# A change to a kernel

A Trainium2 kernel in raw Bass. Each change is traced through the code before it is run; then its result is given, and at the end why.

## The inputs

The reference program's inputs, by name, type and shape:

~~~text
x: float32 [4, 512, 512]
ctx_2048: float32 [4, 512, 512]
mask_BxS2_bk0: bool [4, 512]
L0_attn_q_w: float32 [512, 512]
L0_attn_q_b: float32 [512]
L0_attn_kv_w: float32 [1024, 512]
L0_attn_kv_b: float32 [1024]
L0_attn_o_w: float32 [512, 512]
L0_xattn_gamma: float32 []
L0_ffn_w_gate: float32 [2048, 512]
L0_ffn_w_up: float32 [2048, 512]
L0_ffn_w_down: float32 [512, 2048]
L1_attn_Wqkv: float32 [512, 1536]
L1_attn_bqkv: float32 [1536]
L1_attn_Wo: float32 [512, 512]
L1_attn_bo: float32 [512]
L1_ffn_gate_up_packed: int32 [2816, 64]
L1_ffn_gate_up_scales: float16 [4, 2816]
L1_ffn_down_packed: int32 [512, 176]
L1_ffn_down_scales: float16 [11, 512]
~~~

## The kernel

This version passes the check below. Parts that the changes do not touch are left out, as marked.

~~~python
from contextlib import ExitStack
import concourse.bass as bass
import numpy as np
from concourse import mybir
F32 = mybir.dt.float32
F32R = mybir.dt.float32r
BF16 = mybir.dt.bfloat16
F16 = mybir.dt.float16
I32 = mybir.dt.int32
U32 = mybir.dt.uint32
U8 = mybir.dt.uint8
U16 = mybir.dt.uint16
# ... lines 13 to 16 left out
B, S, D = 4, 512, 512
NT = S // P
NF = D // P
LOWEST = -3.0e38
LN_EPS = 1e-5
# ... lines 22 to 43 stand in the diff
    return last
def split_matmuls(pe, bank, lhs, rhs, tiles, before=None):
    steps = [(a, c, k) for a, c in PASSES for k in range(tiles)]
# ... lines 47 to 51 left out
def wait_apart(eng, past, *waits):
    eng.wait_ge(past, 1)
    for sem, value in waits:
        eng.wait_ge(sem, value)
def there(b, t):
    return 0 <= b * NT + t < B * NT
def wait_tile(eng, sem, b, t, per=1, k=None):
    if there(b, t):
        eng.wait_ge(sem, (b * NT + t) * per + (per if k is None else k))
# ... lines 61 to 68 left out
class Norm:
    def __init__(self, m, X):
        self.X = X
        self.stats = m.sbuf("stats", [P, NT, 6])
        self.mean_var = m.sbuf("mean_var", [P, NT, 2])
        self.var = m.sbuf("var_eps", [P, NT])
        self.rstd = m.sbuf("rstd", [P, NT])
        self.power = m.sbuf("power", [P, NT])
        self.power_set, self.summed, self.measured, self.averaged, self.var_ready, self.rstd_ready, self.normed = (
            m.sem(n) for n in ("power_set", "summed", "measured", "averaged", "var_ready", "rstd_ready", "normed"))
# ... lines 79 to 85 left out
    def variance(self, dve, b):
        dve.wait_ge(self.averaged, (b + 1) * NT)
        dve.tensor_scalar(self.var[:], self.mean_var[:, :, 1], LN_EPS, None, ALU.add).then_inc(self.var_ready, 1)
    def scale(self, dve, b, tiles=range(NT)):
# ... lines 90 to 96 left out
class TileNorm:
    def __init__(self, m, X):
        self.X = X
        self.stats = m.sbuf("stats", [P, NT, 6])
        self.mean_var = m.sbuf("mean_var", [P, NT, 2])
        self.var = m.sbuf("var_eps", [P, NT])
        self.rstd = m.sbuf("rstd", [P, NT])
        self.power = m.sbuf("power", [P, 1])
        self.power_set, self.summed, self.measured, self.averaged, self.var_ready, self.rstd_ready, self.normed = (
            m.sem(n) for n in ("power_set", "summed", "measured", "averaged", "var_ready", "rstd_ready", "normed"))
# ... lines 107 to 110 left out
    def statistics(self, dve, b, t):
# ... lines 112 to 119 left out
        dve.tensor_scalar(self.var[:, i:i + 1], self.mean_var[:, i, 1:2], LN_EPS, None,
                          ALU.add).then_inc(self.var_ready, 1)
    def root(self, pool, b, t):
# ... lines 123 to 125 left out
        wait_tile(pool, self.var_ready, b, t)
        pool.tensor_tensor(self.rstd[:, i:i + 1], self.var[:, i:i + 1], self.power[:], ALU.pow).then_inc(self.rstd_ready, 1)
    def scale(self, dve, b, t):
# ... lines 129 to 132 left out
        dve.tensor_scalar(self.tile(b, t), self.tile(b, t), self.mean_var[:, i, 0:1], self.rstd[:, i:i + 1],
# ... lines 134 to 143 stand in the diff
        bias_turned = m.sbuf("bias_turned", [P, NQ])
# ... lines 145 to 149 left out
        xT = m.sbuf("xT", [P, 2, NF, S], F32R)
        rot = m.sbuf("rot", [P, 2, 2, S])
        qk = m.sbuf("qk", [P, 2, S])
# ... lines 153 to 159 left out
        norm = Norm(m, X)
# ... lines 161 to 189 left out
        def freed(kind, b, i):
            return {"qk": (qk_rotated, b * NQ + i + 1), "fold": (fold_low, i + 1), "bias": (bias_kept, 1),
                    "v": (v_biased, b * NT + i + 1), "scores": (probs_ready, b * NT + i + 1),
# ... lines 193 to 199 stand in the diff
                sp.dma_start(x_raw[0][:, f], rows(xT_in[0])[:, f]).then_inc(xt_loaded[f], 16)
            for tile, source in ((bias[:], qk_bias), (bias_turned[:], qk_bias_turned), (cosT[:], cos), (sinT[:], sin),
                                 (v_column[:], v_bias)):
                sp.dma_start(tile, source).then_inc(consts, 16)
            for c in range(NF):
                sp.dma_start(columns(w_raw[1], c), columns(rows(qk_wT[1]), c)).then_inc(k_loaded[c], 16)
            sp.dma_start(v_raw, rows(v_w)).then_inc(v_loaded, 16)
            sp.dma_start(o_raw, rows(o_wT)).then_inc(o_loaded, 16)
            def x_in_place(b):
                sp.dma_start(X[:, b], rows(x_in[b])).then_inc(x_loaded[b], 16)
            sp.wait_ge(w_low, NQ)
            for f in range(NF):
                sp.dma_start(xt[:, f], rows(xT_in[1])[:, f]).then_inc(xt_loaded[f], 16)
            x_in_place(0)
            sp.wait_ge(x_low, NF)
            x_in_place(3)
            sp.wait_ge(bias_ready, 1)
            x_in_place(1)
            x_in_place(2)
            for b in range(2, B):
                sp.wait_ge(x_low, b * NF)
                for f in range(NF):
                    sp.dma_start(xt[:, f], rows(xT_in[b])[:, f]).then_inc(xt_loaded[f], 16)
        @block.gpsimd
        def _(pool):
            def add(b, o):
                pool.wait_ge(qk_rotated, b * NQ + o + 1)
                if b * NQ + o >= 2:
                    pool.wait_ge(qk_high, b * NQ + o - 1)
                    pool.wait_ge(qk_low, b * NQ + o - 1)
                if b and o < 2:
                    pool.wait_ge(v_low, b * NT)
                pool.tensor_tensor(qk[:, o % 2], rot[:, o % 2, 0], rot[:, o % 2, 1], ALU.add).then_inc(qk_summed, 1)
            def low(b, o):
                pool.wait_ge(qk_high, b * NQ + o + 1)
                pool.tensor_tensor(qkT[:, 1, o], qk[:, o % 2], qkT[:, 0, o].bitcast(F32), ALU.subtract).then_inc(qk_low, 1)
            for b in range(B):
                for o in range(NQ):
                    add(b, o)
                    if o >= 1:
                        low(b, o - 1)
                    if b and o == 5:
                        norm.root(pool, b - 1)
                low(b, NQ - 1)
            norm.root(pool, B - 1)
        @block.scalar
        def _(act):
# ... lines 247 to 298 left out
        def _(dve):
# ... lines 300 to 379 left out
        def _(pe):
# ... lines 381 to 393 left out
            def turn(b, t):
# ... lines 395 to 397 left out
                transpose_tiles(pe, banks[t], probs[:, t].rearrange("p (s n) -> p s n", s=NT), ident).then_inc(p_turned, 1)
# ... lines 399 to 413 left out
            for b in range(B):
# ... lines 415 to 433 left out
                for t in range(NT):
# ... lines 435 to 446 stand in the diff
        self.sums2 = m.sbuf("sums2", [P, 3])
        self.mean = m.sbuf("mean", [P, 3])
        self.rate = m.sbuf("rate", [P, 3])
        self.ones = m.sbuf("ones", [P, P])
        self.loaded = [m.sem(f"loaded_{n}") for n in range(12)]
        self.ones_set, self.summed, self.totals, self.spread, self.measured, self.rated, self.shifted, self.clipped, self.kept = (
            m.sem(n) for n in ("ones_set", "summed", "totals", "spread", "measured", "rated", "shifted", "clipped", "kept"))
        raw = [self.raw[n // 4][:, n % 4] for n in range(8)]
        self.chunks = raw + [raw[n] for n in (2, 3, 6, 7)]
        halves = [raw[n].bitcast(BF16)[:, h * self.CHUNK:(h + 1) * self.CHUNK] for n in (0, 1, 4, 5) for h in range(2)]
        self.homes = [self.first[:]] + halves[:7]
# ... lines 458 to 483 left out
    def keep(self, act, n, home=None):
# ... lines 485 to 491 stand in the diff
    ALL = PAIRS * TILES
# ... lines 493 to 496 left out
    SHIFT_AT = ((14, 2), (14, 7), (15, 6), (16, 2))
# ... lines 498 to 504 stand in the diff
        cH = m.sbuf("cH", [P, 2, NH, D], F32R)
# ... lines 506 to 514 left out
        gamma = m.sbuf("gamma", [P, 1])
        gamma_eye = m.sbuf("gamma_eye", [P, P])
        norm = TileNorm(m, X)
# ... lines 518 to 531 left out
        def turned_tile(n):
# ... lines 533 to 541 stand in the diff
                if g >= 2:
                    sp.wait_ge(stacked, g - 1)
                for half in range(2):
                    for h in range(NH):
                        to, at = slice(64 * half, 64 * half + 64), slice(64 * h, 64 * h + 64)
                        sp.dma_start(xd[to, g % 2, h], X[at, b, pair, :]).then_inc(loaded[g % 2], 16)
                        sp.dma_start(cd[to, g % 2, h],
                                     ctx_in[b, pair * P + 64 * h:pair * P + 64 * h + 64]).then_inc(loaded[g % 2], 16)
                if pair == 1:
                    if b >= 2:
                        sp.wait_ge(o_ready, (b - 1) * NT)
                    sp.dma_start(cT[:, b % 2], rows(ctxT_in[b])).then_inc(cT_loaded[b % 2], 16)
                if FIRST_LOAD <= g < FIRST_LOAD + 8:
                    weights.load(sp, g - FIRST_LOAD, w_ternary)
            for n in (8, 9):
                sp.wait_ge(weights.kept, n - 5)
# ... lines 558 to 563 stand in the diff
                slot = g % 2
# ... lines 565 to 582 left out
            stack(0)
            stack(1)
            for g in range(PAIRS):
# ... lines 586 to 596 stand in the diff
                    act.wait_ge(neg_ready, n + 1)
                    if n >= 4:
                        act.wait_ge(p_turned, n - 3)
                    act.activation(probs[:, n % 4], banks[n % 3][:], ACT.Exp, bias=neg[:, g % 2, k:k + 1],
                                   accum_out=total[:, g % 2, k:k + 1]).then_inc(probs_ready, 1)
                t = n - LAG
                if 0 <= t < ALL and t % TILES in BY_ACT:
                    act.wait_ge(p_turned, t + 1)
                    if t // TILES >= 2:
                        act.wait_ge(o_ready, t // TILES - 1)
                    to, source = turned_tile(t)
                    act.activation(to, source, ACT.Copy).then_inc(kept_by_act, 1)
                if k == 0 and g >= 2:
                    j = g - 2
                    act.wait_ge(spread_ready, j + 1)
                    if j >= 2:
                        act.wait_ge(scaled, j - 1)
                    act.activation(spread[:, j % 2], banks[7][:], ACT.Copy).then_inc(spread_kept, 1)
                if k in (3, 5) and FIRST_SUM <= g < FIRST_SUM + 8:
                    weights.sum(act, g - FIRST_SUM, (3, 5).index(k))
                if (g, k) in KEEP_AT:
# ... lines 618 to 623 stand in the diff
            for n in range((PAIRS - 1) * TILES + 29):
# ... lines 625 to 658 left out
                if (g, k) in CLIP_AT:
# ... lines 660 to 665 stand in the diff
                if n < ALL:
# ... lines 667 to 681 left out
                if 0 <= t < ALL:
# ... lines 683 to 685 left out
                    transpose_tiles(pe, banks[3 + t % 2], probs[:, t % 4].rearrange("p (l q) -> p l q", l=NF),
                                    ident).then_inc(p_turned, 1)
                if g >= 1 and k in (4, 6):
# ... lines 689 to 701 left out
                    if f0 == 2:
# ... lines 703 to 709 left out
                        for qq in range(NF):
                            for hh in range(NH):
                                at = slice(DH * hh, DH * hh + DH)
# ... lines 713 to 719 stand in the diff
    TILES = B * NT
    EPS = 1e-5
# ... lines 722 to 728 stand in the diff
# ... lines 729 to 747 left out
        norm = TileNorm(m, X)
# ... lines 749 to 751 left out
        had_loaded, eye_ready = m.sem("had_loaded"), m.sem("eye_ready")
# ... lines 753 to 768 left out
        for t in range(-1, TILES + 4):
# ... lines 770 to 773 left out
            if tile(t + 1):
                order.append(("qT", t + 1, 0))
# ... lines 776 to 778 left out
# ... lines 779 to 802 stand in the diff
# ... lines 803 to 851 left out
            for t in range(-1, TILES + 4):
# ... lines 853 to 858 stand in the diff
# ... lines 859 to 953 left out
            for t in range(-1, TILES + 4):
# ... lines 955 to 960 stand in the diff
# ... lines 961 to 976 left out
            def step(t):
# ... lines 978 to 1013 left out
                if tile(t - 3):
# ... lines 1015 to 1019 left out
                    for g in range(2):
                        pe.wait_ge(yT_ready, 2 * (t - 3) + g + 1)
                        for a in range(8 * g, 8 * g + 8):
                            last = pe.matmul(banks[4][:], yT[:, a], w_down[:, a], start=a == 0, stop=a == NA - 1)
                    last.then_inc(down_ready, 1)
            pe.wait_ge(had_loaded, 16)
# ... lines 1026 to 1032 stand in the diff
    SCALE = DH ** -0.5
    MASKED = -10000.0
    TILE = (3, 3, 3, 3, 2, 2, 2, 2, 1, 1, 0)
    FIRST = (0, 1, 2, 3, 0, 1, 2, 3, 0, 2, 0)
    HEADS = (1, 1, 1, 1, 1, 1, 1, 1, 2, 2, 4)
# ... lines 1038 to 1048 left out
    PARTS = ((0, 1, 0), (0, 0, 1))
# ... lines 1050 to 1056 stand in the diff
        bias = m.sbuf("bias", [P, 2 * NF])
# ... lines 1058 to 1060 left out
        mask = m.sbuf("mask", [P, P], I32)
        lowest = m.sbuf("lowest", [P, 1])
        xT = m.sbuf("xT", [P, 2, NF, S], F32R)
        v = m.sbuf("v", [P, NT, D])
        qk = m.sbuf("qk", [P, 2, 2, S], F32R)
# ... lines 1066 to 1072 left out
        count = m.sbuf("count", [P, NT * GH])
# ... lines 1074 to 1080 left out
        norm = Norm(m, X)
        flat = pT[:].rearrange("p r h t -> p (r h t)")
        bo = spread[:]
# ... lines 1084 to 1092 left out
            m.sem(n) for n in ("w_high", "w_low", "wo_loaded", "consts", "masks", "scaled_bias", "bias_ready", "bias_kept"))
        x_turned, x_high, x_low, biased = (m.sem(n) for n in ("x_turned", "x_high", "x_low", "biased"))
        qk_ready, qk_high, qk_low, v_ready, v_kept, sums_ready, tails_kept = (
            m.sem(n) for n in ("qk_ready", "qk_high", "qk_low", "v_ready", "v_kept", "sums_ready", "tails_kept"))
        q_stacked, k_stacked = ([m.sem(f"{x}_stacked_{by}") for by in ("sync", "gpsimd")] for x in "qk")
        scores_ready, masked, tops_ready, neg_ready, probs_ready, p_turned, kept_by_act, kept_by_dve = (
            m.sem(n) for n in ("scores_ready", "masked", "tops_ready", "neg_ready", "probs_ready", "p_turned",
                               "kept_by_act", "kept_by_dve"))
        weights_ready, counted, wholed, inverted, spread_ready, spread_kept = (
# ... lines 1102 to 1127 left out
        def tile(n):
            G, k = divmod(n, STEPS)
            i, h, heads = TILE[k], FIRST[k], HEADS[k]
            width = (i + 1) * P
            view = banks[n % 3][:, 0:heads * width].rearrange("p (h s) -> p h s", h=heads)
            return view, i, h, heads, slice(i * GH + h, i * GH + h + heads)
        def stack(eng, G, j, by):
            to, stacked = ((qS, q_stacked), (kS, k_stacked))[j]
            eng.wait_ge(qk_low, 2 * G + j + 1)
            if G >= 2 and j == 0:
                eng.wait_ge(scores_ready, (G - 1) * STEPS)
            for c, part in enumerate(PARTS[j]):
# ... lines 1140 to 1148 stand in the diff
                    stack(sp, 0, 0, 0)
                    stack(sp, 0, 1, 0)
                sp.dma_start(raw(n), piece(rows(wqkv), w, c)).then_inc(w_loaded[n], 16)
            sp.dma_start(w_o[:], rows(wo)).then_inc(wo_loaded, 16)
            for to, source in ((v_column[:], v_bias), (bo, bo_row.to_broadcast([P, D])),
                               (step_in[:], later[:, :, 0:LATER]), (own, own_head[0:LATER])):
                sp.dma_start(to, source).then_inc(consts, 16)
            for G in range(1, GROUPS):
                stack(sp, G, 0, 0)
# ... lines 1158 to 1163 stand in the diff
# ... lines 1164 to 1169 left out
            pool.tensor_copy(mask[:], wT[:, 0:P]).then_inc(masks, 1)
            stack(pool, 0, 0, 1)
# ... lines 1172 to 1177 stand in the diff
                    stack(pool, G, 0, 1)
                    stack(pool, G, 1, 1)
# ... lines 1180 to 1183 left out
                        pool.tensor_tensor(X[:, b, t, :], X[:, b, t, :], o_bias[:], ALU.add).then_inc(biased, 1)
# ... lines 1185 to 1190 stand in the diff
                act.wait_ge(x_turned, b * NF + f + 1)
                act.activation(xT[:, 0, f], banks[bank][:], ACT.Copy).then_inc(x_high, 1)
            def high(G, j):
                act.wait_ge(qk_ready, 2 * G + j + 1)
                if G:
                    for copies in (q_stacked, k_stacked)[j]:
                        act.wait_ge(copies, COPIES * G)
                act.activation(qk[:, j, 0], banks[6][:], ACT.Identity,
# ... lines 1199 to 1223 left out
            def exps(n):
                G = n // STEPS
                view, i, h, heads, columns = tile(n)
# ... lines 1227 to 1245 left out
            for n in range(GROUPS * STEPS + 10):
# ... lines 1247 to 1265 left out
                if G >= 1 and k == 0:
# ... lines 1267 to 1272 stand in the diff
                dve.tensor_tensor(xT[:, 1, f], banks[bank][:], xT[:, 0, f].bitcast(F32), ALU.subtract).then_inc(x_low, 1)
            def low(G, j):
                dve.wait_ge(qk_high, 2 * G + j + 1)
                dve.scalar_tensor_tensor(out=qk[:, j, 1], in0=banks[6][:], scalar=bias[:, j * NF + G % NF:j * NF + G % NF + 1],
                                         in1=qk[:, j, 0].bitcast(F32), op0=ALU.add, op1=ALU.subtract).then_inc(qk_low, 1)
# ... lines 1278 to 1297 left out
            def tops(n):
                G, k = divmod(n, STEPS)
                view, i, h, heads, columns = tile(n)
                own_tile = view[:, :, i * P:(i + 1) * P]
                dve.wait_ge(scores_ready, n + 1)
                if heads == 1:
                    dve.copy_predicated(own_tile[:, 0], mask[:], lowest[:, 0:1].to_broadcast([P, P])).then_inc(masked, 1)
                else:
                    dve.copy_predicated(own_tile, mask[:].unsqueeze(1).to_broadcast([P, heads, P]),
                                        lowest[:, 0:1].unsqueeze(1).to_broadcast([P, heads, P])).then_inc(masked, 1)
# ... lines 1308 to 1349 left out
            for n in range(GROUPS * STEPS + 11):
# ... lines 1351 to 1380 left out
                if 1 <= b < B:
                    if g == 1 and 7 <= k <= 10:
                        norm.statistics(dve, b - 1, k - 7)
                        if k == 10:
                            norm.variance(dve, b - 1)
# ... lines 1386 to 1392 left out
            norm.variance(dve, B - 1)
# ... lines 1394 to 1399 stand in the diff
                    pe.wait_ge(qk_low, 2 * (b * NF))
# ... lines 1401 to 1404 left out
                transpose_tiles(pe, banks[bank], X[:, b][:, :, f * P:(f + 1) * P], ident).then_inc(x_turned, 1)
# ... lines 1406 to 1440 left out
            def score(n):
                G, k = divmod(n, STEPS)
                view, i, h, heads, _ = tile(n)
# ... lines 1444 to 1521 left out
            for n in range(GROUPS * STEPS + 9):
# ... lines 1523 to 1545 left out
                if G < GROUPS:
# ... lines 1547 to 1553 left out
                    for f in range(NF):
                        if b + 1 < B and n - b * NF * STEPS == 2 * STEPS + TURN_X[f][0]:
# ... lines 1556 to 1570 stand in the diff
        self.size = m.sbuf("size", [P, self.NG, GW], U16)
        self.shift = m.sbuf("shift", [P, 1], I32)
        self.scales16 = m.sbuf("scales16", [P, self.NG * NI * 2], F16)
        self.scales = m.sbuf("scales", [P, self.NG, NI, 2])
        self.x_sorted = m.sbuf("x_sorted", [P, NT, D])
        self.loaded = [m.sem(f"loaded_{slot}") for slot in range(self.ROOM)]
        self.scales_loaded, self.scaled, self.shifts_set, self.fields, self.packed, self.unpacked, self.sorted_x = (
            m.sem(n) for n in ("scales_loaded", "scaled", "shifts_set", "fields", "packed", "unpacked", "sorted_x"))
# ... lines 1579 to 1585 left out
    def load_scales(self, sp, gu_scales):
        sp.dma_start(self.scales16[:], gu_scales).then_inc(self.scales_loaded, 16)
# ... lines 1588 to 1609 left out
# ... lines 1610 to 1616 stand in the diff
    KEYS_AT = (1, 1, 2, 2)
    VALUES_AT = (2, 2, 3, 3)
    DROP_AT = 1
# ... lines 1620 to 1626 stand in the diff
        values = m.sbuf("values", [P, 2, 2, NT, D], F32R)
        mask = m.sbuf("mask", [P, S], U8)
# ... lines 1629 to 1631 left out
        xT = m.sbuf("xT", [P, 2, 2, NF, P], F32R)
# ... lines 1633 to 1640 left out
        norm = TileNorm(m, X)
# ... lines 1642 to 1650 left out
        def tiles(bank):
            return bank[:].rearrange("p (k n) -> p k n", k=4)
# ... lines 1653 to 1661 stand in the diff
                sp.dma_start(raw_turned[:, k], rows(ctxT_in[b])[:, k]).then_inc(key_loaded[k], 16)
            def value_piece(b, k):
                sp.wait_ge(value_low, max(NT * (b - 1) + k + 1, 0))
                sp.dma_start(raw[:, k], rows(ctx_in[b])[:, k]).then_inc(value_loaded[k], 16)
            def load_mask(b):
                sp.wait_ge(drop_ready, b)
                sp.dma_start(mask[:], mask_in[b].to_broadcast([P, S])).then_inc(mask_loaded, 16)
# ... lines 1669 to 1681 left out
            for s in range(1, TILES):
# ... lines 1683 to 1690 left out
                for i in range(weights.ROOM, NI):
                    if CUT_AT[i - weights.ROOM] + 1 == s:
# ... lines 1693 to 1698 stand in the diff
                    pool.wait_ge(tops_ready, NT * (b - 1))
                    pool.wait_ge(bested, b - 1)
                pool.tensor_scalar(drop[:, b % 2], mask[:], DROPPED, -DROPPED, ALU.mult, ALU.add).then_inc(drop_ready, 1)
            def low(b, k):
                pool.wait_ge(value_high, NT * b + k + 1)
                pool.tensor_tensor(values[:, b % 2, 1, k], raw[:, k], values[:, b % 2, 0, k].bitcast(F32),
                                   ALU.subtract).then_inc(value_low, 1)
            pool.wait_ge(norm.power_set, 1)
            make_drop(0)
            for k in range(NT):
# ... lines 1709 to 1714 stand in the diff
                for piece in next_pieces(s, VALUES_AT):
# ... lines 1716 to 1721 stand in the diff
                    act.wait_ge(scores_ready, s - 1)
                act.activation(xT[:, s % 2, 0], tiles(banks[s % 2]), ACT.Copy).then_inc(x_high, 1)
            def p_highs(s):
# ... lines 1725 to 1727 left out
                act.activation(pT[:, s % 2, 0], tiles(banks[4 + s % 2]), ACT.Copy).then_inc(p_high, 1)
# ... lines 1729 to 1750 left out
            for s in range(TILES + 1):
# ... lines 1752 to 1763 left out
                if s in SORT_AT:
                    act.wait_ge(norm.normed, NT)
# ... lines 1766 to 1771 stand in the diff
                                  ALU.subtract).then_inc(x_low, 1)
            def p_lows(s):
                dve.wait_ge(p_high, s + 1)
                dve.tensor_tensor(pT[:, s % 2, 1], tiles(banks[4 + s % 2]), pT[:, s % 2, 0].bitcast(F32),
# ... lines 1776 to 1835 left out
# ... lines 1836 to 1841 stand in the diff
                transpose_tiles(pe, banks[s % 2], norm.tile(0, s).rearrange("p (k n) -> p k n", k=4), ident).then_inc(x_turned, 1)
            def turn_p(s):
# ... lines 1844 to 1846 left out
                transpose_tiles(pe, banks[4 + s % 2], probs[:, s % 2].rearrange("p (k n) -> p k n", k=4),
                                ident).then_inc(p_turned, 1)
# ... lines 1849 to 1866 left out
            for s in range(TILES + 1):
# ... lines 1868 to 1871 left out
                if s < TILES:
# ... lines 1873 to 1878 stand in the diff
        order[i] = 4 * (P * (i // 4) + np.arange(P)) + i % 4
    for i in range(8, NI):
# ... lines 1881 to 1887 stand in the diff
    STEPS = B * NI
# ... lines 1889 to 1895 stand in the diff
# ... lines 1896 to 1898 left out
        xT = m.sbuf("xT", [P, 2, NG, S], F32R)
# ... lines 1900 to 1906 left out
        norm = Norm(m, X)
# ... lines 1908 to 1922 left out
        def scale(n, g, half):
            return scales[:, g, n % NI, half:half + 1]
# ... lines 1925 to 1933 stand in the diff
                for t in range(NT):
                    sp.wait_ge(norm.normed, b * NT + t + 1)
                    sp.dma_start(rows(out[b])[:, t], X[:, b, t, :]).then_inc(stored, 16)
# ... lines 1937 to 1942 stand in the diff
# ... lines 1943 to 1947 left out
            def root(k):
                pool.wait_ge(norm.var_ready, k + 1)
                at = columns(ENDS[k])
                pool.tensor_tensor(norm.rstd[:, at], norm.var[:, at], norm.power[:, at], ALU.pow).then_inc(norm.rstd_ready, 1)
# ... lines 1952 to 1957 stand in the diff
# ... lines 1958 to 1968 left out
            for k in (B - 1, B):
# ... lines 1970 to 1975 stand in the diff
# ... lines 1976 to 1990 left out
            def x_highs(b):
                for g in range(NG):
                    act.wait_ge(x_turned, NG * b + g + 1)
                    act.activation(xT[:, 0, g], banks[4 + g][:], ACT.Copy).then_inc(x_high, 1)
# ... lines 1995 to 1997 left out
            def square(b, t):
                act.wait_ge(down_ready, NT * ((b + 1) * NI - 1) + t + 1)
# ... lines 2000 to 2005 left out
            for n in range(STEPS):
# ... lines 2007 to 2021 left out
                if i == NI - 1 and b + 1 < B:
                    x_highs(b + 1)
            high(STEPS - 1)
            for t in range(NT):
# ... lines 2026 to 2031 stand in the diff
# ... lines 2032 to 2054 left out
            def x_lows(b):
                for g in range(NG):
                    dve.wait_ge(x_high, NG * b + g + 1)
                    dve.tensor_tensor(xT[:, 1, g], banks[4 + g][:], xT[:, 0, g].bitcast(F32), ALU.subtract).then_inc(x_low, 1)
# ... lines 2059 to 2072 left out
            def mean(k):
                b, tiles = ENDS[k]
# ... lines 2075 to 2077 left out
            def add(k):
                b, tiles = ENDS[k]
# ... lines 2080 to 2083 left out
            def variance(k):
                b, tiles = ENDS[k]
# ... lines 2086 to 2088 left out
            def normalise(k):
                b, tiles = ENDS[k]
                for t in tiles:
                    dve.wait_ge(norm.rstd_ready, k + 1)
                    dve.tensor_scalar(X[:, b, t, :], X[:, b, t, :], norm.mean_var[:, t, 0:1], norm.rstd[:, t:t + 1],
                                      ALU.subtract, ALU.mult).then_inc(norm.normed, 1)
# ... lines 2095 to 2125 left out
            for k in (B - 1, B):
# ... lines 2127 to 2129 left out
                variance(k)
            for k in (B - 1, B):
# ... lines 2132 to 2137 stand in the diff
                else:
                    pe.wait_ge(up_rest, 3 * n + g)
            def turn_x(b):
                for g in range(NG):
                    if b:
                        up_emptied(b * NI - 1, g)
# ... lines 2144 to 2179 left out
            for n in range(STEPS):
# ... lines 2181 to 2194 left out
                else:
# ... lines 2196 to 2199 left out
                    if i == NI - 1 and b + 1 < B:
                        turn_x(b + 1)
                    if n > 1:
# ... lines 2203 to 2208 stand in the diff
        eye = ctx.enter_context(nc.sbuf_tensor("eye", [P, P], F32))
        banks = [ctx.enter_context(nc.psum_tensor(f"bank{n}", [P, 512], F32)) for n in range(8)]
        ident = eye[:]
        eye_ready = ctx.enter_context(nc.semaphore("eye_ready"))
        with nc.Block() as block:
            @block.gpsimd
            def _(pool):
                pool.memset(eye[:], 0.0).then_inc(eye_ready, 1)
                pool.wait_ge(eye_ready, 1)
# ... lines 2218 to 2240 stand in the diff
    angles = np.arange(S, dtype=np.float32)[None, :] * inv_freq.astype(np.float32)[:, None]
    cos, sin = np.cos(angles).astype(np.float32), np.sin(angles).astype(np.float32)
    return np.concatenate([cos, cos]), np.concatenate([-sin, sin])
def hadamard(n):
    h = np.ones((1, 1), np.float32)
    while h.shape[0] < n:
        h = np.block([[h, h], [h, -h]])
    return h
def causal_tables():
    later, own_head = np.zeros((P, NT - 1, P), np.float32), np.zeros((P, D), np.float32)
# ... lines 2251 to 2255 left out
def lay_out(a):
    cos, sin = (np.stack([t * np.float32(P ** -0.5), t], axis=1) for t in rope_tables())
    later, own_head = causal_tables()
    ca = np.ascontiguousarray
    qk_bias = np.concatenate([a["L0_attn_q_b"], a["L0_attn_kv_b"][:D]]).reshape(2 * NF, P)
# ... lines 2261 to 2285 left out
def kernel(**inputs):
# ... lines 2287 to 2290 left out
    ins = {name: nc.dram_tensor(f"in_{name}", a.shape, mybir.dt.from_np(a.dtype), kind="ExternalInput").ap()
# ... lines 2292 to 2296 left out
~~~

## The check

Each version is built for the chip and then run in the instruction-level simulator with its race detector on. The run must end, and the outputs must be finite and agree with the reference within bounds. A version can fail by a data race, a semaphore race, a deadlock, NaN or inf, wrong values, a read of memory that it has not written, or a refusal by the build. The simulator fills memory that was never written with NaN and refuses most reads of bytes that still belong to an earlier tile.

## Change 1, to the kernel above

~~~diff
--- before.py
+++ after.py
@@ -22,22 +22,22 @@
 ROUND = 1.5 * 2.0 ** 23
 PASSES = ((0, 0), (0, 1), (1, 0))
 class Memory:
-    def __init__(self, nc, ctx, stage):
-        self.nc, self.ctx, self.stage, self.sems = nc, ctx, stage, []
+    def __init__(self, nc, tiles, names, stage):
+        self.nc, self.tiles, self.names, self.stage, self.sems = nc, tiles, names, stage, []
     def sbuf(self, name, shape, dt=F32):
-        return self.ctx.enter_context(self.nc.sbuf_tensor(f"{self.stage}_{name}", shape, dt))
+        return self.tiles.enter_context(self.nc.sbuf_tensor(f"{self.stage}_{name}", shape, dt))
     def sem(self, name):
-        self.sems.append(self.ctx.enter_context(self.nc.semaphore(f"{self.stage}_{name}")))
+        self.sems.append(self.names.enter_context(self.nc.semaphore(f"{self.stage}_{name}")))
         return self.sems[-1]
-    def block(self):
-        self.ctx.callback(self.clear)
-        return self.ctx.enter_context(self.nc.Block())
-    def clear(self):
-        with self.nc.Block() as block:
-            @block.gpsimd
-            def _(pool):
-                for sem in self.sems:
-                    pool.sem_clear(sem)
+class Past:
+    def __init__(self, normed, names, sems):
+        self.normed, self.names, self.sems = normed, names, sems
+    def over(self, eng):
+        eng.wait_ge(self.normed, B * NT)
+    def clear(self, pool, variance):
+        pool.wait_ge(variance, 1)
+        for sem in self.sems:
+            pool.sem_clear(sem)
 def transpose_tiles(pe, bank, source, ident, tiles=4):
     for k in range(tiles):
         last = pe.transpose(bank[:, k * P:(k + 1) * P], source[:, k, :], ident)
@@ -134,10 +134,10 @@
                           ALU.subtract, ALU.mult).then_inc(self.normed, 1)
 def rows(ap):
     return ap.rearrange("(t p) n -> p t n", p=P)
-def rope_attention(nc, x_in, xT_in, qk_wT, v_w, o_wT, qk_bias, qk_bias_turned, v_bias, cos, sin, X, banks, ident):
+def rope_attention(nc, block, names, x_in, xT_in, qk_wT, v_w, o_wT, qk_bias, qk_bias_turned, v_bias, cos, sin, X, banks, ident):
     NQ = 2 * NF
     with ExitStack() as ctx:
-        m = Memory(nc, ctx, "rope")
+        m = Memory(nc, ctx, names, "rope")
         wT = m.sbuf("wT", [P, 2, NF, 2, D], F32R)
         fold = m.sbuf("fold", [P, 2, NF, D], F32R)
         bias = m.sbuf("bias", [P, NQ])
@@ -193,7 +193,6 @@
                     "out": (norm.summed, b * NT + i + 1)}[kind]
         def columns(tile, c):
             return tile[:, :, c * P:(c + 1) * P]
-        block = m.block()
         @block.sync
         def _(sp):
             for f in range(NF):
@@ -435,12 +434,13 @@
                     pe.wait_ge(p_low, b * NT + t + 1)
                     split_matmuls(pe, take("out", b, t), lambda a, k: pT[:, a, t, k * P:(k + 1) * P],
                                   lambda a, k: v[:, a, k], NT).then_inc(out_ready, 1)
+        return Past(norm.normed, names, m.sems)
 class TernaryWeights:
     FF = 4 * D
     CHUNK = FF
     EPS = 1e-5
-    def __init__(self, nc, ctx):
-        m = self.m = Memory(nc, ctx, "weights")
+    def __init__(self, nc, ctx, names):
+        m = self.m = Memory(nc, ctx, names, "weights")
         self.raw = [m.sbuf(f"raw{w}", [P, 4, self.CHUNK]) for w in range(2)]
         self.first = m.sbuf("first", [P, self.CHUNK], BF16)
         self.sums = m.sbuf("sums", [P, 3, 8])
@@ -485,7 +485,7 @@
         act.wait_ge(self.clipped, n + 1)
         act.wait_ge(self.kept, n)
         act.activation(self.homes[n] if home is None else home, self.chunks[n], ACT.Copy, bias=-ROUND).then_inc(self.kept, 1)
-def head_attention(nc, ctx_in, ctxT_in, gamma_in, w_ternary, weights, X, banks, ident):
+def head_attention(nc, block, names, past, ctx_in, ctxT_in, gamma_in, w_ternary, weights, X, banks, ident):
     DH, NH = 64, 2
     TILES = NH * NF
     PAIRS = B * NT
@@ -498,7 +498,7 @@
     CLIP_AT = ((14, 6), (15, 2), (15, 7), (16, 6))
     KEEP_AT = ((15, 5), (16, 1), (16, 3), (16, 6))
     with ExitStack() as ctx:
-        m = Memory(nc, ctx, "heads")
+        m = Memory(nc, ctx, names, "heads")
         xd = m.sbuf("xd", [P, 2, NH, D])
         cd = m.sbuf("cd", [P, 2, NH, D])
         xS = m.sbuf("xS", [P, 2, NH, D], F32R)
@@ -533,9 +533,9 @@
             g, k = divmod(n, TILES)
             h, q = divmod(k, NF)
             return (pT[:, g % 2, h, :, q * P:(q + 1) * P], banks[3 + n % 2][:].rearrange("p (l q) -> p l q", l=NF))
-        block = m.block()
         @block.sync
         def _(sp):
+            past.over(sp)
             sp.dma_start(gamma[:], gamma_in.to_broadcast([P, 1])).then_inc(gamma_loaded, 16)
             for g in range(PAIRS):
                 b, pair = divmod(g, NT)
@@ -558,6 +558,7 @@
                 weights.load(sp, n, w_ternary)
         @block.gpsimd
         def _(pool):
+            past.over(pool)
             pool.memset(weights.ones[:], 1.0).then_inc(weights.ones_set, 1)
             pool.wait_ge(norm.power_set, 1)
             def stack(g):
@@ -586,11 +587,14 @@
                 if g + 2 < PAIRS:
                     stack(g + 2)
                 add(g)
+                if g == 1:
+                    past.clear(pool, norm.var_ready)
                 if g >= 1:
                     norm.root(pool, 0, g - 1)
             norm.root(pool, 0, PAIRS - 1)
         @block.scalar
         def _(act):
+            past.over(act)
             for n in range(ALL + TILES + 1):
                 g, k = divmod(n, TILES)
                 if n < ALL:
@@ -618,6 +622,7 @@
                     weights.keep(act, KEEP_AT.index((g, k)))
         @block.vector
         def _(dve):
+            past.over(dve)
             norm.constants(dve)
             dve.wait_ge(gamma_loaded, 16)
             dve.tensor_scalar(gamma_eye[:], ident, gamma[:, 0:1], None, ALU.mult).then_inc(gamma_ready, 1)
@@ -660,6 +665,7 @@
                     weights.clip(dve, CLIP_AT.index((g, k)))
         @block.tensor
         def _(pe):
+            past.over(pe)
             for n in range(ALL + TILES):
                 g, k = divmod(n, TILES)
                 h, q = divmod(k, NF)
@@ -713,7 +719,8 @@
                                 one = inverse[:, j % 2, hh * NF + qq:hh * NF + qq + 1].to_broadcast([P, DH])
                                 last = pe.matmul(banks[7][at, qq * P:(qq + 1) * P], one, gamma_eye[:], start=True, stop=True)
                         last.then_inc(spread_ready, 1)
-def ternary_ffn(nc, w_ternary, weights, hadamard, X, banks, ident):
+        return Past(norm.normed, names, m.sems)
+def ternary_ffn(nc, block, names, past, w_ternary, weights, hadamard, X, banks, ident):
     FF = 4 * D
     NA = FF // P
     CH = FF // D
@@ -722,7 +729,7 @@
     QB = 128.0
     NORMAL = float(np.float32(1.0 / np.sqrt(FF)))
     with ExitStack() as ctx:
-        m = Memory(nc, ctx, "ternary")
+        m = Memory(nc, ctx, names, "ternary")
         w_down = m.sbuf("w_down", [P, NA, D], BF16)
         had = m.sbuf("had", [P, P])
         eye16 = m.sbuf("eye16", [P, P], BF16)
@@ -779,24 +786,28 @@
         def emptied(kind, t, i):
             return {"yT": (yT_ready, 2 * t + i + 1), "zT": (zT_ready, CH * t + i + 1), "y": (y_kept, CH * t + i + 1),
                     "qT": (qT_ready, t + 1)}[kind]
-        block = m.block()
         @block.sync
         def _(sp):
+            past.over(sp)
             sp.dma_start(had[:], hadamard).then_inc(had_loaded, 16)
             for n in (10, 11):
                 sp.wait_ge(weights.kept, n - 3)
                 weights.load(sp, n, w_ternary)
         @block.gpsimd
         def _(pool):
+            past.over(pool)
             for t in range(TILES + 4):
                 if tile(t):
                     pool.wait_ge(z_ready, CH * (t + 1))
                     if t >= 2:
                         pool.wait_ge(butterfly, 3 * (t - 1))
                     butterflies(pool, z[:, t % 2], z1[:, t % 2], 1).then_inc(first_done, 1)
+                if t == 3:
+                    past.clear(pool, norm.var_ready)
                 norm.root(pool, 0, t - 3)
         @block.scalar
         def _(act):
+            past.over(act)
             SUM_AT = ((0, 2), (0, 3), (1, 0), (1, 1), (1, 2), (1, 3), (2, 0), (2, 1))
             def silus(t, c):
                 if not tile(t):
@@ -853,6 +864,7 @@
                 step(t)
         @block.vector
         def _(dve):
+            past.over(dve)
             norm.constants(dve)
             dve.tensor_copy(eye16[:], ident).then_inc(eye_ready, 1)
             def quantized(t):
@@ -955,6 +967,7 @@
                 step(t)
         @block.tensor
         def _(pe):
+            past.over(pe)
             def take(*use):
                 n = place[use]
                 if n >= 3:
@@ -1026,7 +1039,8 @@
             pe.wait_ge(eye_ready, 1)
             for t in range(-1, TILES + 4):
                 step(t)
-def causal_attention(nc, wqkv, qk_bias, v_bias, wo, bo_row, later, own_head, X, banks, ident):
+        return Past(norm.normed, names, m.sems)
+def causal_attention(nc, block, names, past, wqkv, qk_bias, v_bias, wo, bo_row, later, own_head, X, banks, ident):
     DH, GH = 32, 4
     GROUPS = B * NF
     STEPS = 11
@@ -1050,7 +1064,7 @@
     COPIES = 16 * 3 * GH // 2
     LATER = (NT - 1) * GH
     with ExitStack() as ctx:
-        m = Memory(nc, ctx, "causal")
+        m = Memory(nc, ctx, names, "causal")
         wH = m.sbuf("wH", [P, NF, 3 * D], F32R)
         wL = m.sbuf("wL", [P, NF, 3 * D], F32R)
         w_o = m.sbuf("w_o", [P, NF, D])
@@ -1140,9 +1154,9 @@
                 for h in (2 * by, 2 * by + 1):
                     eng.dma_start(to[DH * c:DH * c + DH, G % 2, h].bitcast(F32),
                                   qk[DH * h:DH * h + DH, j, part].bitcast(F32)).then_inc(stacked[by], 16)
-        block = m.block()
         @block.sync
         def _(sp):
+            past.over(sp)
             sp.dma_start(bias[:], qk_bias).then_inc(bias_loaded, 16)
             for n, (w, c) in enumerate(pieces):
                 if n == 4:
@@ -1158,6 +1172,7 @@
                 stack(sp, G, 1, 0)
         @block.gpsimd
         def _(pool):
+            past.over(pool)
             pool.memset(lowest[:], MASKED).then_inc(masks, 1)
             for i in range(NT):
                 pool.memset(count[:, i * GH:(i + 1) * GH], float(P * (NT - 1 - i))).then_inc(masks, 1)
@@ -1172,6 +1187,8 @@
             stack(pool, 0, 1, 1)
             for G in range(1, GROUPS + 1):
                 b, g = divmod(G, NF)
+                if G == NF + 3:
+                    past.clear(pool, norm.var_ready)
                 if b and g == 3:
                     norm.root(pool, b - 1)
                 if G < GROUPS:
@@ -1185,6 +1202,7 @@
             norm.root(pool, B - 1)
         @block.scalar
         def _(act):
+            past.over(act)
             act.wait_ge(bias_loaded, 16)
             act.activation(extra[:, 0:1], bias[:, 0:1], ACT.Exp).then_inc(warmed, 1)
             def x_highs(b, f, bank):
@@ -1267,6 +1285,7 @@
                     own_weights(G - 1)
         @block.vector
         def _(dve):
+            past.over(dve)
             norm.constants(dve)
             def x_lows(b, f, bank):
                 dve.wait_ge(x_high, b * NF + f + 1)
@@ -1394,6 +1413,7 @@
             norm.scale(dve, B - 1)
         @block.tensor
         def _(pe):
+            past.over(pe)
             w = (wH, wL)
             def turn_x(b, f, bank):
                 if b:
@@ -1556,15 +1576,16 @@
                             turn_x(b + 1, f, TURN_X[f][1])
             for t in range(NT):
                 output(B - 1, t, 6 + t % 2)
+        return Past(norm.normed, names, m.sems)
 GU = 1408
 NI = GU // P
 class Fp4Weights:
     UNPACK = 2.0 ** 14
     NG = 4
     ROOM = 3
-    def __init__(self, nc, ctx):
+    def __init__(self, nc, ctx, names):
         GW = 2 * P
-        m = self.m = Memory(nc, ctx, "fp4_weights")
+        m = self.m = Memory(nc, ctx, names, "fp4_weights")
         self.values = m.sbuf("values", [P, self.NG, NI, GW], F32R)
         self.raw = m.sbuf("raw", [P, self.NG, self.ROOM, GW], U16)
         self.bits = m.sbuf("bits", [P, 2, self.NG, GW], U16)
@@ -1610,7 +1631,7 @@
     def sort(self, act, b, t, X):
         act.activation(self.x_sorted[:, t].rearrange("p (g n j) -> p g n j", g=self.NG, n=4),
                        X[:, b, t, :].rearrange("p (g j n) -> p g n j", g=self.NG, n=4), ACT.Copy).then_inc(self.sorted_x, 1)
-def memory_attention(nc, ctx_in, ctxT_in, mask_in, weights, fp4_in, X, banks, ident):
+def memory_attention(nc, block, names, past, ctx_in, ctxT_in, mask_in, weights, fp4_in, X, banks, ident):
     SCALE = D ** -0.5
     DROPPED = 2.0 ** 105
     TILES = B * NT
@@ -1620,7 +1641,7 @@
     CUT_AT = (3, 4, 6, 7, 8, 10, 11, 12, 13, 14, 15)
     SORT_AT = (8, 9, 10, 11)
     with ExitStack() as stack:
-        m = Memory(nc, stack, "memory")
+        m = Memory(nc, stack, names, "memory")
         raw_turned = m.sbuf("raw_turned", [P, NF, S])
         raw = m.sbuf("raw", [P, NT, D])
         keys = m.sbuf("keys", [P, 2, 2, NF, S], F32R)
@@ -1653,9 +1674,9 @@
         def next_pieces(s, at):
             b, t = divmod(s, NT)
             return [(b + 1, k) for k in range(NT) if at[k] == t and b + 1 < B]
-        block = m.block()
         @block.sync
         def _(sp):
+            past.over(sp)
             gu_packed, gu_scales = fp4_in
             def key_piece(b, k):
                 sp.wait_ge(key_low, max(NF * (b - 1) + k + 1, 0))
@@ -1693,6 +1714,7 @@
                         weights.load(sp, i, gu_packed)
         @block.gpsimd
         def _(pool):
+            past.over(pool)
             def make_drop(b):
                 pool.wait_ge(mask_loaded, 16 * (b + 1))
                 if b >= 2:
@@ -1709,6 +1731,8 @@
                 low(0, k)
             for s in range(TILES + 2):
                 b, t = divmod(s, NT)
+                if s == 2:
+                    past.clear(pool, norm.var_ready)
                 norm.root(pool, 0, s - 2)
                 if t == DROP_AT and b + 1 < B:
                     make_drop(b + 1)
@@ -1716,6 +1740,7 @@
                     low(*piece)
         @block.scalar
         def _(act):
+            past.over(act)
             def x_highs(s):
                 act.wait_ge(x_turned, s + 1)
                 if s >= 2:
@@ -1766,6 +1791,7 @@
                     weights.sort(act, 0, SORT_AT.index(s), X)
         @block.vector
         def _(dve):
+            past.over(dve)
             def x_lows(s):
                 dve.wait_ge(x_high, s + 1)
                 dve.tensor_tensor(xT[:, s % 2, 1], tiles(banks[s % 2]), xT[:, s % 2, 0].bitcast(F32),
@@ -1836,6 +1862,7 @@
             norm.scale(dve, 0, TILES - 1)
         @block.tensor
         def _(pe):
+            past.over(pe)
             def turn_x(s):
                 if s >= 2:
                     pe.wait_ge(x_low, s - 1)
@@ -1873,6 +1900,7 @@
                     turn_p(s)
                 if s + 2 < TILES:
                     turn_x(s + 2)
+        return Past(norm.normed, names, m.sems)
 def hidden_order():
     order = np.empty((NI, P), np.int64)
     for i in range(8):
@@ -1881,7 +1909,7 @@
         order[i, :96] = 4 * (2 * P + np.arange(96)) + i - 8
         order[i, 96:] = 4 * (2 * P + 32 * (i - 8) + np.arange(32)) + 3
     return order
-def fp4_ffn(nc, weights, d_packed, d_scales, out, X, banks, ident):
+def fp4_ffn(nc, block, names, past, weights, d_packed, d_scales, out, X, banks, ident):
     UNPACK = 2.0 ** 14
     RMS_EPS = 1e-6
     NG = 4
@@ -1889,7 +1917,7 @@
     SLOTS = 3
     ENDS = [(b, range(NT)) for b in range(B - 1)] + [(B - 1, range(0, 2)), (B - 1, range(2, NT))]
     with ExitStack() as stack:
-        m = Memory(nc, stack, "fp4")
+        m = Memory(nc, stack, names, "fp4")
         wd = m.sbuf("wd", [P, 2, NI, D], F32R)
         d_raw = m.sbuf("d_raw", [P, 5, D], U16)
         d_scale = m.sbuf("d_scale", [P, 5, D], F16)
@@ -1925,9 +1953,9 @@
         def columns(end):
             b, tiles = end
             return slice(tiles.start, tiles.stop)
-        block = m.block()
         @block.sync
         def _(sp):
+            past.over(sp)
             sp.dma_start(d_raw[:], d_packed).then_inc(d_loaded, 16)
             sp.dma_start(d_scale[:], d_scales.to_broadcast([4, 32, 5, D])).then_inc(ds_loaded, 16)
             for b in range(B):
@@ -1937,6 +1965,7 @@
             sp.wait_ge(stored, 16 * B * NT)
         @block.gpsimd
         def _(pool):
+            past.over(pool)
             def low(n):
                 pool.wait_ge(h_high, n + 1)
                 pool.tensor_tensor(hT[:, n % SLOTS, 1], up[:, n % 2], hT[:, n % SLOTS, 0].bitcast(F32),
@@ -1952,6 +1981,8 @@
             pool.wait_ge(norm.power_set, 1)
             for n in range(STEPS):
                 b, i = divmod(n, NI)
+                if n == NI + 5:
+                    past.clear(pool, norm.var_ready)
                 if b and i == 5:
                     root(b - 1)
                 pool.wait_ge(gate_odd, 2 * n + 2)
@@ -1970,6 +2001,7 @@
                 root(k)
         @block.scalar
         def _(act):
+            past.over(act)
             def even(n, g):
                 if n >= 2:
                     act.wait_ge(h_ready, n - 1)
@@ -2026,6 +2058,7 @@
                 square(B - 1, t)
         @block.vector
         def _(dve):
+            past.over(dve)
             norm.constants(dve)
             def d_cut(i):
                 slot, parts = source(i)
@@ -2132,6 +2165,7 @@
                 normalise(k)
         @block.tensor
         def _(pe):
+            past.over(pe)
             def up_emptied(n, g):
                 if g == 0:
                     pe.wait_ge(up_first, n + 1)
@@ -2203,6 +2237,7 @@
                         down(n - 2, range(2, NT))
             down(STEPS - 2, range(NT))
             down(STEPS - 1, range(NT))
+        return Past(norm.normed, names, m.sems)
 def decoder_kernel(nc, ins, out):
     with ExitStack() as ctx:
         X = ctx.enter_context(nc.sbuf_tensor("X", [P, B, NT, D], F32))
@@ -2218,23 +2253,40 @@
                 pool.affine_select(out=eye[:], in_=eye[:], compare_op=ALU.not_equal, fill=1.0, base=0,
                                    pattern=[[-1, P]], channel_multiplier=1).then_inc(eye_ready, 1)
                 pool.wait_ge(eye_ready, 2)
-        i = ins
-        rope_attention(nc, i["x"], i["xT"], (i["q_wT"], i["k_wT"]), i["v_w"], i["o_wT"],
-                       i["qk_bias"], i["qk_bias_turned"], i["v_bias"], i["cos"], i["sin"], X, banks, ident)
-        with ExitStack() as shared:
-            weights = TernaryWeights(nc, shared)
-            shared.callback(weights.m.clear)
-            w_ternary = (i["w_gate"], i["w_up"], i["w_down"])
-            head_attention(nc, i["ctx"], i["ctxT"], i["gamma"], w_ternary, weights, X, banks, ident)
-            ternary_ffn(nc, w_ternary, weights, i["hadamard"], X, banks, ident)
-        causal_attention(nc, i["wqkv"], i["causal_bias"], i["causal_v_bias"], i["wo"], i["bo"], i["later"],
-                         i["own_head"], X, banks, ident)
-        with ExitStack() as shared:
-            weights = Fp4Weights(nc, shared)
-            shared.callback(weights.m.clear)
-            fp4_in = (i["gu_packed"], i["gu_scales"])
-            memory_attention(nc, i["ctx"], i["ctxT"], i["mask"], weights, fp4_in, X, banks, ident)
-            fp4_ffn(nc, weights, i["d_packed"], i["d_scales"], out, X, banks, ident)
+            @block.tensor
+            def _(pe):
+                pe.wait_ge(eye_ready, 2)
+            def names():
+                return ctx.enter_context(ExitStack())
+            i = ins
+            rope = rope_attention(nc, block, names(), i["x"], i["xT"], (i["q_wT"], i["k_wT"]), i["v_w"], i["o_wT"],
+                                  i["qk_bias"], i["qk_bias_turned"], i["v_bias"], i["cos"], i["sin"], X, banks, ident)
+            with ExitStack() as shared:
+                weight_names = names()
+                weights = TernaryWeights(nc, shared, weight_names)
+                w_ternary = (i["w_gate"], i["w_up"], i["w_down"])
+                heads = head_attention(nc, block, names(), rope, i["ctx"], i["ctxT"], i["gamma"], w_ternary, weights, X, banks, ident)
+                rope.names.close()
+                ternary = ternary_ffn(nc, block, names(), heads, w_ternary, weights, i["hadamard"], X, banks, ident)
+                heads.names.close()
+            ternary.sems += weights.m.sems
+            causal = causal_attention(nc, block, names(), ternary, i["wqkv"], i["causal_bias"], i["causal_v_bias"], i["wo"], i["bo"],
+                                      i["later"], i["own_head"], X, banks, ident)
+            ternary.names.close()
+            weight_names.close()
+            with ExitStack() as shared:
+                weights = Fp4Weights(nc, shared, names())
+                fp4_in = (i["gu_packed"], i["gu_scales"])
+                memory = memory_attention(nc, block, names(), causal, i["ctx"], i["ctxT"], i["mask"], weights, fp4_in, X, banks, ident)
+                causal.names.close()
+                fp4 = fp4_ffn(nc, block, names(), memory, weights, i["d_packed"], i["d_scales"], out, X, banks, ident)
+                memory.names.close()
+        with nc.Block() as block:
+            @block.gpsimd
+            def _(pool):
+                pool.sem_clear(eye_ready)
+                for sem in weights.m.sems + fp4.sems:
+                    pool.sem_clear(sem)
 def rope_tables():
     half = P // 2
     inv_freq = (np.float32(1.0) / np.float32(10000.0) ** (np.arange(half, dtype=np.float32) / np.float32(half)))
~~~

### Trace

1. Hunks, in order.
- `Memory`: tiles enter `self.tiles`, semaphores enter `self.names`; `block()` and `clear()` go. New class `Past` with `over` (wait `normed >= 16`) and `clear` (wait `variance >= 1`, then `sem_clear` on the earlier stage's semaphores).
- `rope_attention`: takes `block`, `names`; loses `m.block()`; returns `Past`.
- `TernaryWeights`, `Fp4Weights`: take `names`.
- `head_attention`, `ternary_ffn`, `causal_attention`, `memory_attention`, `fp4_ffn`: lose `m.block()`; `past.over` heads all five engines; `past.clear(pool, norm.var_ready)` at `g == 1`, `t == 3`, `G == NF + 3`, `s == 2`, `n == NI + 5`; each returns `Past`.
- `decoder_kernel`: all six stages share the eye block; PE waits `eye_ready >= 2`; semaphore stacks close one stage late; `ternary.sems += weights.m.sems`; a last block clears `eye_ready`, the fp4 weight semaphores and `fp4.sems`.

2. What goes with the removed blocks. Each stage lost its block end and its clear block. Apart from the waits on the shared weight semaphores, the passing code has no other wait between stages, so those boundaries carried the rest of the cross-stage order for SBUF, banks and semaphores. The replacement is `eng.wait_ge(self.normed, B * NT)`, that is 16.

3. Does `normed` reach 16? `TileNorm.scale` ends in `.then_inc(self.normed, 1)`, one per tile, 16 tiles. `normalise` in fp4 covers 4+4+4+2+2 = 16. The body of `Norm.scale` is left out; rope's and causal's norms use that class, and fp4's store waits `b * NT + t + 1` on it, the same count. No deadlock shows at the gate.

4. Does the 16th increment cover every earlier access? Tiles are freed when a stage function returns, so the next stage's tiles can take the same bytes. The last scale needs `rstd_ready`, which needs `var_ready`, which follows the statistics of the last output tile. In rope that chain goes back through `.then_inc(out_ready, 1)` to the last PE matmul. Work off that chain would be unordered:
- heads ACT: `spread_kept` for j = 15 comes at n = 136 (g = 17, k = 0), the last trip of `range(ALL + TILES + 1)`; its consumer lines are left out. `weights.keep` at (16, 6) writes `homes[3]`, which is a weights tile that outlives the stage.
- heads SP: loads 8 and 9 write `chunks[8]` and `chunks[9]`, also weights tiles, with semaphores in `weight_names`.
- causal pool: the `X + o_bias` add raises `biased`; the waits on it are left out.
No printed access to a freed tile lies off the chain.

5. `ident` readers. The first block's end used to order `affine_select` before them. PE now has `pe.wait_ge(eye_ready, 2)`. DVE reads `ident` in `dve.tensor_scalar(gamma_eye[:], ident, ...)` behind `past.over(dve)`, which follows rope's PE work and so the eye. Whether rope's DVE or ACT reads `ident` is left out. The printed reads are ordered.

6. The clear: has every engine passed `wait_ge(past.normed, 16)` before pool zeroes it? The Trainium skill, "Trainium Architecture — The Big Picture", states that engines run their own streams and synchronise only through semaphores, so `var_ready >= 1` has to depend on work of all five.
- heads, g = 1: the first variance follows the tile output, which needs `xd`/`cd` loads (SP), `stack` (pool), scores (PE) and Exp (ACT), each behind its `over`. DVE raises `var_ready` itself.
- ternary, t = 3: the same trip calls `norm.root(pool, 0, 0)`, which already waits `var_ready >= 1`, so no new cycle arises. SP is covered by `pe.wait_ge(had_loaded, 16)` ahead of all PE steps.
- causal, G = 7: b = 1, g = 3, directly before `norm.root(pool, 0)`. SP is covered by the weight loads.
- memory, s = 2: before `norm.root(pool, 0, 0)`. SP is covered by the key loads.
- fp4, n = 16: b = 1, i = 5, before `root(0)` with its `var_ready >= 1`. SP is covered if the variance follows `down`, which needs `d_raw`.
Each clear stands where pool waited for the same value already.

7. Are earlier increments finished when cleared? All increments on the chain of step 4 precede `normed = 16`. Could one off the chain land late? Rope's four `x_in_place` loads and the `xt` loads feed compute. An earlier stage's waits on each engine stand before that engine's `over` in program order, so step 6 covers them as well. The weight semaphores (`loaded[0..11]`, `kept`) are cleared in causal at G = 7, after ternary's `w_down` matmuls, which need chunks 8 to 11. In memory attention `sorted_x` and the `loaded` slots belong to the fp4 weights and are cleared only in the last block. No printed increment outlives its clear.

8. Reuse of semaphore numbers. `rope.names.close()` runs after heads is traced, so ternary may receive rope's numbers. Those are cleared by pool at heads g = 1. Ternary's first use on any engine follows `heads.normed >= 16`, which needs `norm.root(pool, 0, PAIRS - 1)`, later in pool's program than the clear. `sem_clear` is a sequencer operation, executed before the later root is dispatched. The same holds down the chain: causal may take rope's or heads' numbers (cleared by ternary t = 3), the fp4 weights and memory also ternary's and the ternary weights' (causal G = 7), and fp4 also causal's (memory s = 2). One gap to test: `TernaryWeights` allocates while rope's names are still open, so its numbers are fresh. `Fp4Weights` semaphores are first used behind `causal.normed`. Every reuse follows its clear.

9. Aliasing: `ternary.sems` is the list `m.sems`, extended before causal is traced, so the clear sees both sets. In the last block `weights` is the `Fp4Weights` object. `memory.sems` is cleared in fp4. All sets are cleared once.

10. Semaphore count. The Trainium skill, "Trainium Kernel Development and Optimization", gives 256 per core. Up to two stages plus a weight set are now live. Ternary weights hold 12 + 9 = 21. Causal's printed lines give 8+4+7+4+8+6+7 = 44, plus lines left out. The peak (ternary, its weights, causal) cannot be totalled, but stages of that size stay well under 256. How many the runtime reserves, the Trainium skill does not say here. SBUF lifetimes are unchanged.

11. PSUM. A new stage's first PE write to a bank follows `over`, hence the previous stage's last bank reads on the norm chain. ACT's last read of `banks[7]` in heads feeds tile 15's scaling (`scaled`), whose lines are left out.

12. Builder behaviour. One block now receives several `@block.<engine>` bodies per engine, and stacks close out of nesting order. Tiles are freed inside an open block. How the builder treats these is not printed, and the verdict does not rest on it.

13. Weighing. No printed line gives a certain fault. The gates reach 16, the clears add no cycle, and reuse follows each clear. The riskiest new access is `pool.sem_clear` on the previous `normed` while SP may still be waiting on it; it is closed by `pool.wait_ge(variance, 1)` together with lines such as `pe.wait_ge(had_loaded, 16)`. The remaining risks, in order: a semaphore race on a clear whose order runs through omitted lines, a data race from trailing work off the norm chain, and a build refusal. The forecast is a pass, with moderate confidence.

Verdict before the run: it passes the check (chance of passing: 57 in 100).

### Result

The version failed with a semaphore race.

~~~text
SemaphoreRace: Pool (I-22219) drains, which waits for semaphore $128  to reach 1536, the software DGE's count for the DMAs it queued on it, but the semaphore is at 0 after being decremented or cleared without a dma_reset: on hardware Pool is still waiting (dma_reset the semaphore before clearing it).
~~~

## Trying a fix

Pool's drain waits for $128 to reach 1536, the software DGE's count for the DMAs it queued on it. Causal's `stack(pool, ...)` queues such DMAs: `COPIES` is 16 * 3 * 4 // 2 = 96, times 16 groups, 1536. So $128 is one of the two `_stacked_gpsimd` semaphores; the other has the same count. Both are in causal's `m.sems`, which `past.clear(pool, norm.var_ready)` at `s == 2` in memory attention zeroes. Before the change, causal's block ended ahead of the clear; likely Pool drained there. Now one block holds all stages, so the likely drain at its end finds 0. The clear moved inside the block is the fault. The repair must keep both counts, and their numbers unused, until the block ends, then clear them. That order is the passing version's.

~~~diff
--- before.py
+++ after.py
@@ -1041,5 +1041,5 @@
                 step(t)
         return Past(norm.normed, names, m.sems)
-def causal_attention(nc, block, names, past, wqkv, qk_bias, v_bias, wo, bo_row, later, own_head, X, banks, ident):
+def causal_attention(nc, block, names, queued, past, wqkv, qk_bias, v_bias, wo, bo_row, later, own_head, X, banks, ident):
     DH, GH = 32, 4
     GROUPS = B * NF
@@ -1109,5 +1109,6 @@
         qk_ready, qk_high, qk_low, v_ready, v_kept, sums_ready, tails_kept = (
             m.sem(n) for n in ("qk_ready", "qk_high", "qk_low", "v_ready", "v_kept", "sums_ready", "tails_kept"))
-        q_stacked, k_stacked = ([m.sem(f"{x}_stacked_{by}") for by in ("sync", "gpsimd")] for x in "qk")
+        q_stacked, k_stacked = ([(queued if by == "gpsimd" else m).sem(f"{x}_stacked_{by}")
+                                 for by in ("sync", "gpsimd")] for x in "qk")
         scores_ready, masked, tops_ready, neg_ready, probs_ready, p_turned, kept_by_act, kept_by_dve = (
             m.sem(n) for n in ("scores_ready", "masked", "tops_ready", "neg_ready", "probs_ready", "p_turned",
@@ -2271,5 +2272,6 @@
                 heads.names.close()
             ternary.sems += weights.m.sems
-            causal = causal_attention(nc, block, names(), ternary, i["wqkv"], i["causal_bias"], i["causal_v_bias"], i["wo"], i["bo"],
+            queued = Memory(nc, ctx, names(), "queued")
+            causal = causal_attention(nc, block, names(), queued, ternary, i["wqkv"], i["causal_bias"], i["causal_v_bias"], i["wo"], i["bo"],
                                       i["later"], i["own_head"], X, banks, ident)
             ternary.names.close()
@@ -2286,5 +2288,5 @@
             def _(pool):
                 pool.sem_clear(eye_ready)
-                for sem in weights.m.sems + fp4.sems:
+                for sem in queued.sems + weights.m.sems + fp4.sems:
                     pool.sem_clear(sem)
 def rope_tables():
~~~

The two gpsimd copy semaphores now live in a name stack that stays open, so no stage clears or reuses them. They stand at 1536 when the shared block drains, and the last block clears them. Two more numbers stay live through memory attention and fp4, a small addition. The remaining risks are another queued semaphore in a left-out line, or a race that this stop hid. A pass is more likely than not. Chance of passing: 77 in 100.

The patched version passed the check.

The run confirms that keeping the two semaphores live and uncleared until the last block lets the version pass; the patched version was not run on a chip. It cures the fault and keeps the shared block, the gates and the other clears. It gives up the early clear and reuse of two numbers. "The repair must keep both counts" is too strong: the message also offers a `dma_reset` before the clear. "Two more numbers stay live through memory attention and fp4" holds for fp4 alone: `causal.names.close()` runs after memory attention is traced, so both numbers were held through that stage already. That the stop is the block's end stays a guess. No other printed Pool code issues DMAs.

## Why change 1 failed

The rule comes from the message: a semaphore whose DMAs Pool has still to drain needs a `dma_reset` before a clear. What protected these lines before the change was the order of blocks: `clear()` ran in its own `nc.Block()`, after the stage's block had closed, so the drain likely came first. The message says Pool would still be waiting on hardware, so a hang; not run on a chip.

The trace in hindsight. Step 7 went wrong where it says of an earlier stage's waits that "step 6 covers them as well": Pool's drain waits on a causal semaphore after the clear. Its line "No printed increment outlives its clear." is not refuted, since the semaphore stood at 0, but it does not settle the clear. The step tested only whether increments land and whether written waits pass before the clear. It never sorted the cleared semaphores by who increments them. Step 10 counted `q_stacked` and `k_stacked` among its 44 without a further look.

The printed code shows `for by in ("sync", "gpsimd")`, `stack(pool, G, 0, 1)` and `.then_inc(stacked[by], 16)`: DMAs issued from Pool, on semaphores in `causal.sems`. Step 2 listed the lost block ends but accepted `over` as their replacement, and missed that each `past.clear` runs inside the block, where the clear it replaces ran after its block's end. That reversal was visible. The drain's count rule is not printed and appears only in the message.

Step 10's "well under 256" had no total behind it. Step 8 gave no source for its claim about `sem_clear` execution order, and the runs do not test it alone. Step 12 set only the builder's unprinted behaviour aside; what Pool waits for when it drains is unprinted behaviour too, which no step weighed, and it decided the run. Step 13 put a semaphore race on a clear first among the remaining risks, but tied it to omitted lines, while the DMAs and the clear at fault are printed.

To carry over. When blocks are merged and `sem_clear` moves inside a block, list which cleared semaphores are incremented by DMAs issued from GpSimd. Those need their clear after Pool has drained their DMAs, as in a later block here, or the `dma_reset` that the message names before it.
